# A change to a kernel

A Trainium2 kernel in raw Bass. Each change is traced through the code before it is run; then its result is given, and at the end why.

## The inputs

The reference program's inputs, by name, type and shape:

~~~text
dense_ctx: float32 [1024, 16]
ids: int32 [1024, 39]
tbl_0: float32 [1250, 16]
tbl_1: float32 [12500, 16]
tbl_2: float32 [125000, 16]
tbl_3: float32 [1000, 16]
tbl_4: float32 [125000, 16]
tbl_5: float32 [1250, 16]
tbl_6: float32 [125000, 16]
tbl_7: float32 [1250, 16]
tbl_8: float32 [125000, 16]
tbl_9: float32 [1000, 16]
tbl_10: float32 [125000, 16]
tbl_11: float32 [1250, 16]
tbl_12: float32 [125000, 16]
tbl_13: float32 [125000, 16]
tbl_14: float32 [1250, 16]
tbl_15: float32 [1250, 16]
tbl_16: float32 [125000, 16]
tbl_17: float32 [1000, 16]
tbl_18: float32 [125000, 16]
tbl_19: float32 [1000, 16]
tbl_20: float32 [12500, 16]
tbl_21: float32 [1000, 16]
tbl_22: float32 [1000, 16]
tbl_23: float32 [125000, 16]
tbl_24: float32 [1250, 16]
tbl_25: float32 [125000, 16]
tbl_26: float32 [125000, 16]
tbl_27: float32 [12500, 16]
tbl_28: float32 [1250, 16]
tbl_29: float32 [1000, 16]
tbl_30: float32 [1250, 16]
tbl_31: float32 [125000, 16]
tbl_32: float32 [125000, 16]
tbl_33: float32 [1250, 16]
tbl_34: float32 [1250, 16]
tbl_35: float32 [1000, 16]
tbl_36: float32 [12500, 16]
tbl_37: float32 [12500, 16]
tbl_38: float32 [1250, 16]
W_top1: float32 [208, 512]
b_top1: float32 [512]
W_top2: float32 [512, 256]
b_top2: float32 [256]
W_top3: float32 [256, 1]
L0_rec_W0: float32 [1521, 128]
L0_rec_W1: float32 [2496, 128]
~~~

## The kernel

This version passes the check below. Parts that the changes do not touch are left out, as marked.

~~~python
from contextlib import ExitStack
import numpy as np
import concourse.bass as bass
from concourse import mybir
ALU = mybir.AluOpType
ACT = mybir.ActivationFunctionType
AX = mybir.AxisListType
F32 = mybir.dt.float32
F32R = mybir.dt.float32r
BF16 = mybir.dt.bfloat16
I32 = mybir.dt.int32
P = 128
BATCH, FIELDS, DIM, MAPS = 1024, 39, 16, 128
NEXT = MAPS // 2
DENSE, TOP1, TOP2 = 16, 512, 256
BLOCKS = BATCH // P
QUARTERS = 4
TILES = BLOCKS * QUARTERS
DT = DIM // QUARTERS
BANK = 512
COLS = DT * P
PAIR = 2
# ... lines 23 to 26 left out
REST_AT = (0, 32, 64)
ROWS_R = REST_AT[-1] + REST
CH0 = FULL0 + 1
OWN = FULL0 - 1
PART = DIM - DT
# ... lines 32 to 37 stand in the diff
KR = LOW_AT + FPAD
TILE_EVENTS = "FVR0F0FV0HTVWFF"
FIRST_EVENTS = "FFR0F0FF0FKTWFF"
# ... lines 41 to 48 stand in the diff
XSEL = 2
SLOTS = 2
NSPLIT = 9
NLOW = 8
NPROD = 10
FILL_LEAD = 3
MULT_LEAD = 4
ACT_LEAD = 2
# ... lines 57 to 59 left out
LOW_LEAD = 1
# ... lines 61 to 64 left out
STORE_LAG = 3
# ... lines 66 to 69 left out
FIRST_FIELDS = 20
CUTS = 10
HOT_AT = (0, 1, 2, 3, 5)
# ... lines 73 to 84 stand in the diff
    found = []
    for q, events in enumerate(tiles):
        kinds = list(events)
# ... lines 88 to 96 left out
def plan():
    events, done = [], {}
    def add(kind, at):
        if kind in AHEAD and at >= TILES:
            return
        if kind in TOWER and at < 0:
            kind = "-"
        layer = layer_of(kind)
        if kind in "HKR":
# ... lines 106 to 110 left out
    for kind, tile in HEAD_EVENTS:
        add(kind, tile)
    for t in range(TILES):
        kinds = first_block()[t] if t < QUARTERS else block_events()[t % QUARTERS]
        for kind in kinds:
# ... lines 116 to 119 left out
    for kind, b in TAIL_EVENTS:
# ... lines 121 to 126 left out
    found = [[(r, two[c * P + r]) for r in range(P)] for c in range(FULL0)]
# ... lines 128 to 139 left out
def selections():
    sel = np.zeros((KR, CH0, P), np.float32)
# ... lines 142 to 155 left out
def build(nc, ids, tables, places_in, small_in, counts_in, sel_in, fold_in, w0a_in, w0b_in, w1_in, dense_in, top1_in, b1_in, top2_in, b2_in,
          top3_in, eye_in, out):
    events = plan()
    n_ev = len(events)
# ... lines 160 to 176 stand in the diff
    first, last, split_of = {}, {}, {}
# ... lines 178 to 183 stand in the diff
    def opens(e):
        return first[layer_of(events[e][0]), events[e][1]] == e
    def low_closes(tile):
        return split_of[tile] + LAG1 > last["1", tile]
    def closes(e):
        return last[layer_of(events[e][0]), events[e][1]] == e
    def prod(e):
        return (upto["steps1"][e] - 1) % NPROD
    def half(e):
# ... lines 193 to 200 stand in the diff
    with ExitStack() as ctx:
        def sb(name, shape, dt=F32):
            return ctx.enter_context(nc.sbuf_tensor(name, shape, dt))
        def sem(name):
            return ctx.enter_context(nc.semaphore(name))
        ids_now = sb("ids_now", [P, FIELDS], I32)
        ids_all = sb("ids_all", [P, BLOCKS, FIELDS], I32)
        rows = sb("rows", [P, FIELDS * DIM])
        rows_kept = sb("rows_kept", [P, DIM, FPAD])
        xrows = sb("xrows", [FPAD, XRING, COLS])
        xsel = sb("xsel", [KR, XSEL, COLS], F32R)
# ... lines 212 to 215 left out
        w0h = sb("w0h", [P, CH0, MAPS], F32R)
        w0l = sb("w0l", [P, CH0, MAPS], F32R)
        w1 = sb("w1", [P, CH1, MAPS])
        w1x = sb("w1x", [P, 2, MAPS], F32R)
        w1h = sb("w1h", [P, len(split_chunks), PAIR, MAPS], F32R)
        w1l = sb("w1l", [P, len(split_chunks), PAIR, MAPS], F32R)
        sel = sb("sel", [KR, CH0, P], F32R)
        fold = sb("fold", [P, CH0, FIELDS])
        eye = sb("eye", [P, P])
# ... lines 225 to 236 left out
        places = sb("places", [FIRST_FIELDS, P], I32)
        place_i = sb("place_i", [FIRST_FIELDS, P], I32)
        place_b = sb("place_b", [FIRST_FIELDS, P], BF16)
        eye_b = sb("eye_b", [FIRST_FIELDS, FIRST_FIELDS], BF16)
# ... lines 241 to 247 stand in the diff
        small = products[:, 2:6, :].rearrange("p n c -> p (n c)")[:, 0:FIRST_FIELDS * CUTS * DIM]
        hot = products[:, 6:9, :].rearrange("p n c -> p (n c)")[:, 0:FIRST_FIELDS * P]
# ... lines 250 to 256 stand in the diff
        all_loaded = sem("all_loaded")
        places_loaded = sem("places_loaded")
        small_loaded = sem("small_loaded")
        place_ready = sem("place_ready")
        cut_ready = sem("cut_ready")
        placed = sem("placed")
        hot_ready = sem("hot_ready")
        found = sem("found")
        masked_ready = sem("masked_ready")
        kept = sem("kept")
        own_ready = sem("own_ready")
        w_high = sem("w_high")
        w0_loaded = sem("w0_loaded")
# ... lines 270 to 277 stand in the diff
        dense_loaded = sem("dense_loaded")
        folded = sem("folded")
        w_ready = sem("w_ready")
# ... lines 281 to 287 stand in the diff
        rounded = sem("rounded")
        low_v = sem("low_v")
        low_w = sem("low_w")
        low_p = sem("low_p")
        split0_done = sem("split0_done")
# ... lines 293 to 321 left out
        def wait_low(engine, e, i):
            if events[e][0] in "HV":
                engine.wait_ge(low_p, through("low_p", e, i))
            elif events[e][0] in "KW":
                engine.wait_ge(low_w, through("low_w", e, i))
            else:
                engine.wait_ge(low_v, through("low_v", e, i))
        def wait_split(engine, e, i):
            if events[e][0] in LAYER0:
                engine.wait_ge(split0_done, through("splits0", e, i))
            else:
                engine.wait_ge(split1_done, through("splits1", e, i))
        def wait_read(engine, e, i):
            if events[e][0] == "F":
                engine.wait_ge(native_done, through("native", e, i))
            elif events[e][0] in "VW":
                wait_low(engine, e, i)
            else:
                wait_split(engine, e, i)
        def wait_halves(engine, e, i):
# ... lines 342 to 347 stand in the diff
            if e < head:
                return -1, -1, -1
            b, at = min((e - head) // per_block, BLOCKS), e - head
            at -= b * per_block
# ... lines 352 to 367 left out
        def _(sp):
            def spread_x(e, i):
                _, tile, c = events[e]
                was = user_before(e, "steps1", NPROD)
                if was is not None:
# ... lines 373 to 394 stand in the diff
                if kind_of(e - 1) == "M" and events[e - 1][1] + 1 < BLOCKS:
                    sp.wait_ge(filled, through("fills", e - 1, i))
                    load_dense(events[e - 1][1] + 1, i)
            sp.dma_start(ids_now[:], ids[0]).then_inc(ids_loaded, 16)
            sp.dma_start(places[:], places_in).then_inc(places_loaded, 16)
            sp.dma_start(counts[:], counts_in).then_inc(places_loaded, 16)
            sp.dma_start(eye[:], eye_in).then_inc(places_loaded, 16)
            sp.dma_start(small, small_in).then_inc(small_loaded, 16)
            sp.dma_start(stage_w0a, w0a_in).then_inc(w0_loaded, 16)
            sp.dma_start(stage_w0b, w0b_in).then_inc(w0_loaded, 16)
            sp.dma_start(fold[:], fold_in).then_inc(w0_loaded, 16)
            sp.dma_start(stage_sel, sel_in).then_inc(sel_loaded, 16)
            sp.dma_start(w1[:].rearrange("p c m -> p (c m)"), w1_in).then_inc(w1_loaded, 16)
            sp.dma_start(ids_all[:], ids.rearrange("b p f -> p b f")).then_inc(all_loaded, 16)
            sp.dma_start(top1[:], top1_in).then_inc(top_loaded, 16)
            sp.dma_start(top2[:], top2_in).then_inc(top_loaded, 16)
            sp.dma_start(top3[:], top3_in).then_inc(top_loaded, 16)
            sp.dma_start(b1[:], b1_in).then_inc(top_loaded, 16)
            sp.dma_start(b2[:], b2_in).then_inc(top_loaded, 16)
            sp.wait_ge(setup_v, 1)
            load_dense(0, 0)
            timeline(sp, slots_of)
            sp.wait_ge(y_ready, BLOCKS + 1)
            sp.dma_start(out, y_row[:, P:]).then_inc(stored, 16)
            sp.wait_ge(stored, 16)
        @block.gpsimd
        def _(pool):
# ... lines 422 to 428 stand in the diff
                    wait_split(pool, was, i)
                pool.wait_ge(rounded, through("rounds", e, i))
                pool.tensor_tensor(zl[:, lo(e), :], products[:, prod(e), :], zh[:, half(e), :].bitcast(F32),
                                   ALU.subtract).then_inc(low_p, 1)
            def low_last(e, i):
                was = user_before(e, "whole", NLOW)
                if was is not None:
                    wait_split(pool, was, i)
                pool.wait_ge(rounded, through("rounds", e, i))
                pool.tensor_tensor(zl[:, lo(e), 0:COLS], products[:, prod(e), COLS:WIDE],
                                   zh[:, half(e), 0:COLS].bitcast(F32), ALU.subtract).then_inc(low_p, 1)
# ... lines 440 to 446 stand in the diff
                    n, of = late.index(at), len(late) + len(free_slots(1, 0, GATHER_END))
                elif at in early and b + 1 < BLOCKS:
                    n, of = before + early.index(at), before + len(early)
                else:
                    return ()
# ... lines 452 to 460 stand in the diff
                    low1(e + LOWP_LEAD, i)
                if e < head or b >= BLOCKS:
                    return
                for f in gathers_at(b, at):
                    gather(f)
            pool.wait_ge(ids_loaded, 16)
            for f in range(FIRST_FIELDS, FIELDS):
# ... lines 468 to 498 stand in the diff
                dve.tensor_tensor(xsel[LOW_AT:KR, tile % XSEL, :], slot_of(e)[0:FPAD, 0, :],
                                  xsel[0:FPAD, tile % XSEL, :].bitcast(F32), ALU.subtract).then_inc(x_split, 1)
            def multiply(e, i):
                _, tile, _ = events[e]
                if opens(e):
                    dve.wait_ge(hid_ready, tile + 1 + i * QUARTERS)
                uses = sum(k in LAYER1 and prod(x) == prod(e) for x, (k, _, _) in enumerate(events[:e + 1]))
                dve.wait_ge(spread[prod(e)], 48 * uses + i * (48 * a_block["steps1"] // NPROD))
                to = products[:, prod(e), :].rearrange("p (a b) -> p a b", a=PAIR)
                dve.tensor_tensor(to, to, hid[:, tile % 2:tile % 2 + 1, :].to_broadcast([P, PAIR, COLS]),
                                  ALU.mult).then_inc(multiplied, 1)
            def low0(e, i):
                was = user_before(e, "whole", NLOW)
                if was is not None:
                    wait_split(dve, was, i)
                dve.wait_ge(squared, through("steps0", e, i))
                dve.tensor_tensor(zl[:, lo(e), :], slot_of(e).rearrange("p a b -> p (a b)"),
                                  zh[:, half(e), :].bitcast(F32), ALU.subtract).then_inc(low_v, 1)
            def low_rest(e, i):
                dve.wait_ge(squared, through("steps0", e, i))
                to = zh[REST_AT[2]:ROWS_R, half(e), 0:COLS]
                dve.tensor_tensor(to, slot_of(e)[REST_AT[2]:ROWS_R, 0, :], to.bitcast(F32),
                                  ALU.subtract).then_inc(low_v, 1)
            def low1(e, i):
                was = user_before(e, "whole", NLOW)
# ... lines 524 to 528 left out
            def low_last(e, i):
                was = user_before(e, "whole", NLOW)
# ... lines 531 to 540 left out
            def sum_last(which, feat, lo, b, i, ready, part, feats):
                dve.wait_ge(ready, QUARTERS * (b + 1) + i * QUARTERS)
                dve.wait_ge(part, 2 * (b + 1) + i * 2)
                if b > 0:
                    dve.wait_ge(filled, through("fills", first["M", b - 1], i))
                dve.tensor_reduce(feat[lo:P, :], maps[lo:P, which, PART:].rearrange("p d b -> p b d"), AX.X,
                                  ALU.add).then_inc(feats, 1)
            def sum_rest():
                tile = TILES - 1
                wait_split(dve, split_of[tile], 0)
                dve.wait_ge(native_done, through("native", last["1", tile], 0))
                dve.wait_ge(cur_part, 2 * BLOCKS)
                dve.wait_ge(filled, through("fills", first["M", BLOCKS - 2], 0))
                for d in range(DT):
                    if d > 0:
                        dve.wait_ge(last_sum, d)
                    ins = dve.scalar_tensor_tensor(feat_c[:], acc[tile % 2][:, d * P:(d + 1) * P], 0.0,
                                                   maps[:, 1, PART, :] if d == 0 else feat_c[:], ALU.max, ALU.add)
# ... lines 559 to 565 stand in the diff
                if kind_of(e + LOW_LEAD) == "W":
                    low1(e + LOW_LEAD, i)
                if kind_of(e + MULT_LEAD) in tuple(LAYER1):
# ... lines 569 to 578 stand in the diff
                if (q, at) in DIRECT_PARTS:
                    sum_part(0, NEXT, DIRECT_PARTS.index((q, at)), b, i, direct_ready, direct_part)
                if (q, at) == DIRECT_LAST:
                    sum_last(0, feat_d, NEXT, b, i, direct_ready, direct_part, direct_feats)
# ... lines 583 to 592 left out
            def keep(g):
                lo, hi = g * FOUNDS, min(FIRST_FIELDS, (g + 1) * FOUNDS)
                n = hi - lo
                dve.wait_ge(found, g + 1)
                dve.tensor_tensor(masked[:, g % 2, 0:n * CUTS * DIM].rearrange("p (f d) -> p f d", d=DIM),
                                  psum[:, FOUND_AT[g], 0:n * CUTS * DIM].rearrange("p (f d) -> p f d", d=DIM),
                                  cut_hot[:, lo:hi, :].rearrange("p f c -> p (f c)").unsqueeze(2)
                                  .to_broadcast([P, n * CUTS, DIM]), ALU.mult).then_inc(masked_ready, 1)
                dve.wait_ge(masked_ready, g + 1)
                dve.tensor_reduce(rows_kept[:, :, lo:hi].rearrange("p d f -> p f d"),
# ... lines 603 to 608 stand in the diff
            dve.wait_ge(place_ready, 1)
            dve.tensor_copy(place_b[:], place_i[:]).then_inc(place_ready, 1)
            dve.wait_ge(ids_loaded, 16)
            dve.tensor_scalar(cut_i[:], ids_now[:, 0:FIRST_FIELDS], 7, None,
                              ALU.logical_shift_right).then_inc(cut_ready, 1)
            dve.wait_ge(cut_ready, 1)
            dve.tensor_copy(cut[:], cut_i[:]).then_inc(cut_ready, 1)
            dve.wait_ge(cut_ready, 2)
            dve.tensor_tensor(cut_hot[:], cut[:].unsqueeze(2).to_broadcast([P, FIRST_FIELDS, CUTS]),
                              counts[:, 1:].unsqueeze(1).to_broadcast([P, FIRST_FIELDS, CUTS]),
                              ALU.is_equal).then_inc(cut_ready, 1)
            for n in range(len(HOT_AT)):
                place_hot(n)
# ... lines 622 to 633 stand in the diff
            rest_l = slice(REST_AT[1], REST_AT[1] + REST)
# ... lines 635 to 661 stand in the diff
                wait_halves(act, e, i)
                r, n = (ROWS_R, 1) if events[e][0] == "R" else (P, PAIR)
                src = slot_of(e)[0:r, 0:n, :].rearrange("p a b -> p (a b)")
                act.activation(zh[0:r, half(e), 0:n * COLS], src, ACT.Square).then_inc(high0_ready, 1)
                act.activation(src, src, ACT.Square).then_inc(squared, 1)
            def round_high(e, i):
                act.wait_ge(multiplied, through("steps1", e, i))
                wait_halves(act, e, i)
                act.copy(zh[:, half(e), :], products[:, prod(e), :]).then_inc(rounded, 1)
            def round_last(e, i):
                act.wait_ge(multiplied, through("steps1", e, i))
                wait_halves(act, e, i)
                act.copy(zh[:, half(e), 0:COLS], products[:, prod(e), COLS:WIDE]).then_inc(rounded, 1)
            def relu0(tile, i):
                a = acc[tile % 2]
                wait_split(act, last["0", tile], i)
                if tile >= 2:
                    act.wait_ge(multiplied, through("steps1", last["1", tile - 2], i))
# ... lines 680 to 690 left out
            def copy_y(e, b, i):
                at = (b + 1) * P + i * P
                to = y_row[:, at:at + P] if isinstance(i, int) else y_row[:, bass.ds(at, P)]
                act.copy(to, slot_of(e)[0:1, 1, 0:P]).then_inc(y_ready, 1)
            def tower_pieces(e):
                kind, b, _ = events[e]
# ... lines 697 to 710 left out
            def tower(e, i):
                kind, b, _ = events[e]
# ... lines 713 to 716 left out
                if kind == "M":
                    for m in range(TOP1 // P):
                        ins = act.activation(act1[:, m, :], slot_of(e)[:, 0, m * P:(m + 1) * P], ACT.Relu,
                                             bias=b1[:, m:m + 1])
                    ins.then_inc(top1_act, 1)
                    copy_y(e, b - 1, i)
                if kind == "N":
                    for m in range(TOP2 // P):
                        ins = act.activation(act2[:, m, :], slot_of(e)[:, 0, m * P:(m + 1) * P], ACT.Relu,
                                             bias=b2[:, m:m + 1])
                    ins.then_inc(top2_act, 1)
                if kind == "Y":
                    copy_y(e, b, i)
            def slots_of(e, i):
                for tile in range(TILES):
                    if last["0", tile] + RELU_LAG == e:
                        relu0(tile, i)
                if kind_of(e + TOWER_LEAD) in tuple(TOWER):
# ... lines 735 to 741 stand in the diff
                if kind_of(e + ROUND_LEAD) in ("V", "W"):
                    round_high(e + ROUND_LEAD, i)
                for tile in range(TILES):
                    if last["1", tile] + 1 == e and tile < TILES - 1:
# ... lines 746 to 749 left out
            act.copy(sel[:].rearrange("p s m -> p (s m)"), stage_sel).then_inc(sel_ready, 1)
            act.wait_ge(w1_loaded, 16)
            act.copy(w1x[:, 0, :], w1[:, HALF, :]).then_inc(w_high, 1)
            for n, c in enumerate(split_chunks):
                act.copy(w1h[:, n], w1[:, c:c + PAIR, :]).then_inc(w_high, 1)
            act.wait_ge(folded, 1)
            act.copy(stage_own, acc[0][0:FIELDS, 0:MAPS]).then_inc(own_ready, 1)
            act.wait_ge(own_ready, 1)
            act.copy(w0h[:].rearrange("p c m -> p (c m)"), stage_w0a).then_inc(w_high, 1)
# ... lines 759 to 762 left out
        def _(pe):
            def third_layer(e, b, i):
                pe.wait_ge(top2_act, b + 2 + i)
                for q in range(TOP2 // P):
                    ins = pe.matmul(slot_of(e)[0:1, 1, 0:P], top3[:, q:q + 1], act2[:, q, :],
                                    start=(q == 0), stop=(q == TOP2 // P - 1))
                return ins
            def fill_pieces(e):
                kind, b, _ = events[e]
                if kind == "M":
# ... lines 773 to 777 left out
                    pe.wait_ge(cur_feats, BLOCKS)
# ... lines 779 to 781 left out
                if kind == "N":
                    for q in range(TOP1 // P):
                        pe.wait_ge(last_act1, q + 1)
                        for m in range(TOP2 // P):
                            ins = pe.matmul(slot_of(e)[:, m, 0:P], top2[:, q, m * P:(m + 1) * P], act1[:, q, :],
                                            start=(q == 0), stop=(q == TOP1 // P - 1))
                            if q == TOP1 // P - 1:
                                ins.then_inc(last_top2, 1)
                if kind == "Y":
                    for q in range(TOP2 // P):
                        pe.wait_ge(last_act2, q + 1)
                        ins = pe.matmul(slot_of(e)[0:1, 1, 0:P], top3[:, q:q + 1], act2[:, q, :],
                                        start=(q == 0), stop=(q == TOP2 // P - 1))
# ... lines 795 to 805 stand in the diff
                        pe.wait_ge(y_ready, b + 1 + i)
                    else:
                        pe.wait_ge(top2_act, b + 2 + i)
                to = slot_of(e)
# ... lines 810 to 812 left out
                if kind == "M":
# ... lines 814 to 817 left out
                    for m in range(TOP1 // P):
                        for q, f in enumerate((feat_c, feat_d)):
                            ins = pe.matmul(to[:, 0, m * P:(m + 1) * P], top1[:, q, m * P:(m + 1) * P], f[:],
                                            start=(q == 0), stop=(q == 1))
                    ins.then_inc(filled, 1)
                    return
                if kind == "N":
                    pe.wait_ge(top1_act, tile + 1 + i)
                    for m in range(TOP2 // P):
                        for q in range(TOP1 // P):
                            ins = pe.matmul(to[:, 0, m * P:(m + 1) * P], top2[:, q, m * P:(m + 1) * P], act1[:, q, :],
# ... lines 829 to 848 stand in the diff
                kind, tile, _ = events[e]
                if opens(e) and kind in LAYER0 and tile >= 2:
                    pe.wait_ge(cur_ready, tile - 1 + i * QUARTERS)
                if opens(e) and kind in LAYER1:
                    pe.wait_ge(direct_ready, tile + 1 + i * QUARTERS)
            def native(e, i):
                kind, tile, c = events[e]
                wait_acc(e, i)
                pe.wait_ge(multiplied, through("steps1", e, i))
                chunks = range(PAIR if kind == "F" else 1)
                for n in chunks:
                    ins = pe.matmul(acc[tile % 2], w1[:, c + n, :], products[:, prod(e), n * COLS:(n + 1) * COLS],
                                    start=(opens(e) and n == 0),
                                    stop=(closes(e) and n == chunks[-1] and not low_closes(tile)))
# ... lines 863 to 873 stand in the diff
                for n in range(PAIR):
                    ins = pe.matmul(acc[tile % 2], w0h[:, c + n, :], zl[:, lo(e), n * COLS:(n + 1) * COLS],
                                    start=False, stop=(closes(e) and n == PAIR - 1))
                ins.then_inc(split0_done, 1)
            def rest0(e, i):
                _, tile, c = events[e]
# ... lines 880 to 886 stand in the diff
                pe.matmul(acc[tile % 2], w1x[:, 0, :], zh[:, half(e), 0:COLS], start=False, stop=False)
                pe.matmul(acc[tile % 2], w1x[:, 1, :], zl[:, lo(e), 0:COLS], start=False,
# ... lines 889 to 894 stand in the diff
                        pe.matmul(acc[tile % 2], w[:, split_chunks.index(c), n, :],
                                  zh[:, half(e), n * COLS:(n + 1) * COLS], start=False, stop=False)
            def low1(e, i):
                _, tile, c = events[e]
                wait_low(pe, e, i)
                for n in range(PAIR):
                    ins = pe.matmul(acc[tile % 2], w1h[:, split_chunks.index(c), n, :],
# ... lines 902 to 910 stand in the diff
                if kind_of(e) == "R":
                    rest0(e, i)
                if kind_of(e - LAG1) in ("H", "K"):
# ... lines 914 to 916 left out
                if kind_of(e) in ("F", "H", "K"):
                    native(e, i)
                if kind_of(e) == "0":
                    high0(e, i)
# ... lines 921 to 927 stand in the diff
            for f in range(FIRST_FIELDS):
                ins = pe.matmul(psum[:, HOT_AT[f // HOTS], f % HOTS * P:(f % HOTS + 1) * P],
                                eye_b[:, f:f + 1].to_broadcast([FIRST_FIELDS, P]), place_b[:], start=True, stop=True)
                if f % HOTS == HOTS - 1:
                    ins.then_inc(placed, 1)
            pe.wait_ge(small_loaded, 16)
            width = CUTS * DIM
            for f in range(FIRST_FIELDS):
                pe.wait_ge(hot_ready, f // HOTS + 1)
                ins = pe.matmul(psum[:, FOUND_AT[f // FOUNDS], f % FOUNDS * width:(f % FOUNDS + 1) * width],
                                hot[:, f * P:(f + 1) * P], small[:, f * width:(f + 1) * width], start=True, stop=True)
                if f % FOUNDS == FOUNDS - 1 or f == FIRST_FIELDS - 1:
                    ins.then_inc(found, 1)
            pe.wait_ge(setup_v, 3)
            for c in range(CH0):
                ins = pe.matmul(acc[0][0:FIELDS, 0:MAPS], fold[:, c, :], stage_w0a[:, c * MAPS:(c + 1) * MAPS],
# ... lines 944 to 952 stand in the diff
    import concourse.bacc as bacc
    from concourse.bass_utils import run_bass_kernel_spmd
    nc = bacc.Bacc("TRN2", target_bir_lowering=False, num_devices=1)
    arrays = {}
    def given(name, a):
        a = np.ascontiguousarray(a)
        arrays[name] = a
        return nc.dram_tensor(name, a.shape, mybir.dt.from_np(a.dtype), kind="ExternalInput").ap()
# ... lines 961 to 968 left out
    small = small.reshape(CUTS, P, FIRST_FIELDS, DIM).transpose(1, 2, 0, 3).reshape(P, -1)
    counts = np.concatenate([np.arange(P)[:, None], np.tile(np.arange(CUTS), (P, 1))], axis=1).astype(np.float32)
    ids = np.asarray(inputs["ids"])[:, order].reshape(BLOCKS, P, FIELDS)
    w0 = np.asarray(inputs["L0_rec_W0"]).reshape(FIELDS, FIELDS, MAPS)[order][:, order].reshape(-1, MAPS)
# ... lines 973 to 980 stand in the diff
    top1[:, 0] = t1[NEXT:NEXT + MAPS]
    top1[NEXT:, 1] = t1[0:NEXT]
    top1[0:DENSE, 1] = t1[NEXT + MAPS:]
    args = [
# ... lines 985 to 1001 left out
        nc.dram_tensor("y_dram", (1, BATCH), F32, kind="ExternalOutput").ap(),
# ... lines 1003 to 1006 left out
~~~

## The check

Each version is built for the chip and then run in the instruction-level simulator with its race detector on. The run must end, and the outputs must be finite and agree with the reference within bounds. A version can fail by a data race, a semaphore race, a deadlock, NaN or inf, wrong values, a read of memory that it has not written, or a refusal by the build. The simulator fills memory that was never written with NaN and refuses most reads of bytes that still belong to an earlier tile.

## Change 1, to the kernel above

~~~diff
--- before.py
+++ after.py
@@ -32,6 +32,7 @@
 CH1 = -(-FIELDS // 2)
 FPAD = 2 * CH1
 HALF = CH1 - 1
+TWICE = FPAD - 3
 QUARTER = P // 4
 SPREADS = ((QUARTER, NEXT, 0), (0, QUARTER, 1), (P - QUARTER, QUARTER, 1))
 LOW_AT = 64
@@ -41,8 +42,10 @@
 FIRST_TILES = 2
 TOWER_AT = {1: (12, "M"), 2: (13, "N")}
 AHEAD = {"F": 0, "H": 0, "K": 0, "V": 0, "W": 0, "0": 1, "R": 1, "T": 2}
+TRANSPOSED = "TQ"
 LAYER0, LAYER1, SPLIT1, WHOLE, TOWER = "0R", "FHKVW", "HKVW", "0HKVW", "MNY"
-HEAD_EVENTS = [("T", 0), ("R", 0), ("0", 0), ("0", 0), ("0", 0), ("T", 1)] + [("-", None)] * 3
+HEAD_EVENTS = [("Q", 0), ("0", 0), ("T", 0), ("0", 0), ("R", 0), ("0", 0), ("T", 1)] + [("-", None)] * 3
+HEAD_SLOTS = (0, 1, 0, 2, 1, 0, 1)
 TAIL_EVENTS = [("-", None)] * 6 + [(k, BLOCKS - 1) for k in TOWER]
 RING = 4
 XRING = 2
@@ -73,12 +76,14 @@
 HOTS = FIRST_FIELDS // len(HOT_AT)
 FOUND_AT = (6, 7, 0, 1, 2, 3, 5)
 FOUNDS = -(-FIRST_FIELDS // len(FOUND_AT))
-LAY_OUT_AT = (27, 34)
-GATHER_AT = (30, 54)
+LAY_OUT_AT = {27: (0,), 34: (1, 2)}
+GATHER_AT = {30: 0, 54: 2}
 GATHER_END = 30
-FIELD_PARTS = ((0, FIRST_FIELDS), (FIRST_FIELDS, FIELDS))
-AWAKE = 48
-AWAKE_AT = {-2: 7, 0: 5}
+FIELD_PARTS = ((0, FIRST_FIELDS), (FIRST_FIELDS, 33), (33, FIELDS))
+EARLY = 2
+EARLY_ROWS = 32
+AWAKE = 30
+AWAKE_AT = {-2: 7, 1: 5}
 def layer_of(kind):
     return "1" if kind in LAYER1 else "0" if kind in LAYER0 else kind
 def with_tower(tiles):
@@ -160,17 +165,19 @@
     head = len(HEAD_EVENTS)
     per_block = sum(map(len, block_events()))
     block_at = [head + per_block * b for b in range(BLOCKS)]
-    counted = {"fills": "T" + LAYER0 + TOWER, "slots": "T" + LAYER0 + TOWER, "copies": "T", "steps0": LAYER0,
+    counted = {"fills": TRANSPOSED + LAYER0 + TOWER, "slots": TRANSPOSED + LAYER0 + TOWER, "copies": TRANSPOSED,
+               "selected": TRANSPOSED, "steps0": LAYER0,
                "splits": LAYER0 + SPLIT1, "whole": WHOLE, "splits0": LAYER0, "splits1": SPLIT1, "steps1": LAYER1,
                "native": "FHK", "rounds": SPLIT1, "low_v": "0R", "low_w": "KW", "low_p": "HV"}
     upto = {}
     for name, kinds in counted.items():
         n, upto[name] = 0, []
-        for kind, _, _ in events:
-            n += kind in kinds
+        for kind, tile, _ in events:
+            n += kind in kinds and not (name == "copies" and (kind, tile) == ("T", 0))
             upto[name].append(n)
     a_block = {name: to[block_at[2]] - to[block_at[1]] for name, to in upto.items()}
-    assert not (a_block["slots"] % SLOTS or a_block["splits"] % NSPLIT or a_block["steps1"] % NPROD or a_block["whole"] % NLOW)
+    assert len(FIELD_PARTS) == 3 and not (a_block["slots"] % SLOTS or a_block["splits"] % NSPLIT or a_block["steps1"] % NPROD or a_block["whole"] % NLOW)
+    first_split = next(e for e, event in enumerate(events) if event[0] in "VW")
     split_chunks = sorted({c for kind, _, c in events if kind in "VW"})
     def through(name, e, i):
         return upto[name][e] + i * a_block[name]
@@ -178,6 +185,7 @@
     for e, (kind, tile, c) in enumerate(events):
         layer = layer_of(kind)
         first.setdefault((layer, tile), e)
+        first.setdefault((kind, tile), e)
         last[layer, tile] = e
         if kind in SPLIT1:
             split_of[tile] = e
@@ -193,8 +201,24 @@
         return (upto["splits"][e] - 1) % NSPLIT
     def lo(e):
         return (upto["whole"][e] - 1) % NLOW
+    def slot_no(e):
+        n = upto["slots"][e]
+        return HEAD_SLOTS[n - 1] if n <= len(HEAD_SLOTS) else n % SLOTS
     def slot_of(e):
-        return slot[(upto["slots"][e] - 1) % SLOTS]
+        return slot[slot_no(e)]
+    def slot_user_before(e):
+        users = [x for x in range(e) if events[x][0] in counted["slots"] and slot_no(x) == slot_no(e)]
+        return users[-1] if users else None
+    def xbuf(e):
+        return (upto["selected"][e] - 1) % XSEL
+    def rows_for(e):
+        kind, tile, c = events[e]
+        return first["Q", 0] if tile == 0 and c < EARLY * PAIR else first["T", tile]
+    def last_reader(e):
+        return max(x for x, event in enumerate(events) if event[0] in LAYER0 and event[1] == events[e][1]
+                   and rows_for(x) == e)
+    def stores(tile):
+        return 16 * (tile // RING + 1 + (tile % RING == 0))
     def user_before(e, name, back):
         n = upto[name][e] - back
         return None if n < 1 else upto[name].index(n)
@@ -241,7 +265,7 @@
         cut_i = sb("cut_i", [P, FIRST_FIELDS], I32)
         cut = sb("cut", [P, FIRST_FIELDS])
         cut_hot = sb("cut_hot", [P, FIRST_FIELDS, CUTS])
-        x_dram = nc.dram_tensor("x_dram", (RING, 2, CH1, COLS), F32, kind="Internal").ap()
+        x_dram = nc.dram_tensor("x_dram", (RING, FPAD, COLS), F32, kind="Internal").ap()
         stage_sel = maps[:].rearrange("p a d b -> p (a d b)")[0:KR, 0:CH0 * P]
         stage_w0a = products[:, 1, 0:CH0 * MAPS]
         stage_w0b = products[:, 0, 0:CH0 * MAPS]
@@ -250,7 +274,7 @@
         masked = products[:, 9, :].rearrange("p (a c) -> p a c", a=2)[:, :, 0:FOUNDS * CUTS * DIM]
         stage_own = stage_w0a[0:FIELDS, OWN * MAPS:(OWN + 1) * MAPS]
         psum = ctx.enter_context(nc.psum_tensor("psum", [P, 8, BANK], F32))
-        slot = [psum[:, PAIR * s:PAIR * s + PAIR, :] for s in range(SLOTS)]
+        slot = [psum[:, at:at + PAIR, :] for at in (0, PAIR, 6)]
         acc = [psum[:, 4 + s, :] for s in range(2)]
         hid = psum[:, 6:8, :]
         ids_loaded = sem("ids_loaded")
@@ -270,8 +294,8 @@
         w1_loaded = sem("w1_loaded")
         sel_loaded = sem("sel_loaded")
         top_loaded = sem("top_loaded")
-        gathered = [sem(f"gathered{n}") for n in range(2)]
-        laid_out = [sem(f"laid_out{n}") for n in range(2)]
+        gathered = [sem(f"gathered{n}") for n in range(3)]
+        laid_out = [sem(f"laid_out{n}") for n in range(3)]
         setup_v = sem("setup_v")
         spread = [sem(f"spread{n}") for n in range(NPROD)]
         x_stored = [sem(f"x_stored{n}") for n in range(RING)]
@@ -281,7 +305,10 @@
         sel_ready = sem("sel_ready")
         filled = sem("filled")
         copied = sem("copied")
+        x_ready = sem("x_ready")
         x_split = sem("x_split")
+        late_rows = sem("late_rows")
+        w1_low = sem("w1_low")
         high0_ready = sem("high0_ready")
         squared = sem("squared")
         multiplied = sem("multiplied")
@@ -342,6 +369,8 @@
             was = user_before(e, "splits", NSPLIT)
             if was is not None:
                 wait_split(engine, was, i)
+        def part_of(f):
+            return next(n for n, (lo, hi) in enumerate(FIELD_PARTS) if lo <= f < hi)
         def kind_of(e):
             return events[e][0] if 0 <= e < n_ev else None
         def tile_slot(e):
@@ -373,22 +402,30 @@
                     wait_read(sp, was, i)
                 if opens(e) and tile == 0:
                     sp.wait_ge(x_stored[0], 16)
+                if tile == 0 and 2 * (c + PAIR) > EARLY_ROWS:
+                    sp.wait_ge(x_stored[0], stores(0))
                 for at, n, h in SPREADS:
                     if at == P - QUARTER and closes(e) and tile + 1 < TILES:
-                        sp.wait_ge(x_stored[(tile + 1) % RING], 16 * ((tile + 1) // RING + 1) + i * 16)
-                    src = x_dram[tile % RING, h, c:c + PAIR, :]
+                        sp.wait_ge(x_stored[(tile + 1) % RING], stores(tile + 1) + i * 16)
+                    src = x_dram[tile % RING, 2 * c + PAIR * h:2 * c + PAIR * h + PAIR, :]
                     sp.dma_start(products[at:at + n, prod(e), :].rearrange("p (n c) -> p n c", n=PAIR),
                                  src.partition_broadcast(n)).then_inc(spread[prod(e)], 16)
             def store_x(e, i):
-                tile = events[e][1]
-                sp.wait_ge(copied, through("copies", e, i))
-                sp.dma_start(x_dram[tile % RING].rearrange("h n c -> (h n) c"),
-                             xrows[:, tile % XRING, :]).then_inc(x_stored[tile % RING], 16)
+                kind, tile, _ = events[e]
+                lo, hi = (0, EARLY_ROWS) if kind == "Q" else (EARLY_ROWS if tile == 0 else 0, FPAD)
+                if (kind, tile) == ("T", 0):
+                    sp.wait_ge(late_rows, 1)
+                else:
+                    sp.wait_ge(copied, through("copies", e, i))
+                sp.dma_start(x_dram[tile % RING, lo:hi, :],
+                             xrows[lo:hi, tile % XRING, :]).then_inc(x_stored[tile % RING], 16)
             def load_dense(b, i):
                 src = dense_in[b] if isinstance(i, int) else dense_in[bass.ds(b + i, 1)].rearrange("a d n -> (a d) n")
                 sp.dma_start(feat_d[0:DENSE, :], src).then_inc(dense_loaded, 16)
             def slots_of(e, i):
-                if kind_of(e - STORE_LAG) == "T":
+                if e - 2 * STORE_LAG == first["T", 0]:
+                    store_x(first["T", 0], i)
+                if kind_of(e - STORE_LAG) in tuple(TRANSPOSED) and e - STORE_LAG != first["T", 0]:
                     store_x(e - STORE_LAG, i)
                 if kind_of(e + SPREAD_LEAD) in tuple(LAYER1):
                     spread_x(e + SPREAD_LEAD, i)
@@ -422,7 +459,7 @@
             def gather(f):
                 pool.indirect_dma_start(rows[:, f * DIM:(f + 1) * DIM], None, tables[f],
                                         bass.IndirectOffsetOnAxis(ap=ids_now[:, f:f + 1],
-                                                                  axis=0)).then_inc(gathered[f >= FIRST_FIELDS], 16)
+                                                                  axis=0)).then_inc(gathered[part_of(f)], 16)
             def low1(e, i):
                 was = user_before(e, "whole", NLOW)
                 if was is not None:
@@ -440,7 +477,7 @@
             def free_slots(b, lo, hi):
                 return [at for at in range(lo, hi) if kind_of(block_at[b] + at + LOWP_LEAD) not in ("H", "V")]
             def gathers_at(b, at):
-                late = free_slots(1, GATHER_AT[0], per_block)
+                late = free_slots(1, min(GATHER_AT), per_block)
                 early = free_slots(min(b, 1), 0, GATHER_END)
                 before = 0 if b == 0 else len(late)
                 if at in late and b + 2 < BLOCKS:
@@ -452,9 +489,8 @@
                 return range(FIELDS * n // of, FIELDS * (n + 1) // of)
             def slots_of(e, i):
                 b, at = place_of(e)
-                for part in range(2):
-                    if e >= head and at == GATHER_AT[part] and b + 2 < BLOCKS:
-                        pool.wait_ge(laid_out[part], b + 2 + i)
+                if e >= head and at in GATHER_AT and b + 2 < BLOCKS:
+                    pool.wait_ge(laid_out[GATHER_AT[at]], b + 2 + i)
                 if kind_of(e + LOWP_LEAD) == "H":
                     low_last(e + LOWP_LEAD, i)
                 if kind_of(e + LOWP_LEAD) == "V":
@@ -468,31 +504,45 @@
                 gather(f)
             pool.wait_ge(laid_out[0], 1)
             pool.wait_ge(laid_out[1], 1)
+            pool.wait_ge(laid_out[2], 1)
+            for n, c in enumerate(split_chunks):
+                pool.wait_ge(w_high, n + 2)
+                pool.tensor_tensor(w1l[:, n], w1[:, c:c + PAIR, :], w1h[:, n].bitcast(F32),
+                                   ALU.subtract).then_inc(w1_low, 1)
             timeline(pool, slots_of)
         @block.vector
         def _(dve):
             rows_df = rows[:].rearrange("p (f d) -> p d f", d=DIM)
-            def lay_out(b, part, i):
-                lo, hi = FIELD_PARTS[part]
-                here = b == 0 and part == 0
+            def lay_out(b, parts, i):
+                lo, hi = FIELD_PARTS[parts[0]][0], FIELD_PARTS[parts[-1]][1]
+                here = b == 0 and lo == 0
                 if here:
                     dve.wait_ge(kept, len(FOUND_AT))
-                else:
-                    dve.wait_ge(gathered[part], 16 * (hi - lo) * (b + part) + i * (16 * (hi - lo)))
+                for part in parts:
+                    n = 16 * (FIELD_PARTS[part][1] - FIELD_PARTS[part][0])
+                    if not here:
+                        dve.wait_ge(gathered[part], n * (b + (part > 0)) + i * n)
                 if b > 0:
                     dve.wait_ge(filled, through("fills", first["T", QUARTERS * b - 1], i))
                 if b + 1 < BLOCKS:
                     at = (b + 1) * FIELDS + lo + i * FIELDS
                     flat = ids_all[:].rearrange("p b f -> p (b f)")
-                    dve.tensor_copy(ids_now[:, lo:hi], flat[:, at:at + hi - lo] if isinstance(i, int) else
-                                    flat[:, bass.ds(at, hi - lo)])
+                    ins = dve.tensor_copy(ids_now[:, lo:hi], flat[:, at:at + hi - lo] if isinstance(i, int) else
+                                          flat[:, bass.ds(at, hi - lo)])
                 if here:
-                    dve.tensor_copy(rows_kept[:, :, FIELDS:FPAD],
-                                    rows_kept[:, :, HALF:HALF + 1]).then_inc(laid_out[part], 1)
+                    ins.then_inc(laid_out[0], 1)
                     return
-                if lo <= HALF < hi:
-                    dve.tensor_copy(rows_kept[:, :, FIELDS:FPAD], rows_df[:, :, HALF:HALF + 1])
-                dve.tensor_copy(rows_kept[:, :, lo:hi], rows_df[:, :, lo:hi]).then_inc(laid_out[part], 1)
+                if lo <= TWICE < hi:
+                    dve.tensor_copy(rows_kept[:, :, FIELDS:FPAD], rows_df[:, :, TWICE:TWICE + 1])
+                dve.tensor_copy(rows_kept[:, :, lo:hi], rows_df[:, :, lo:hi]).then_inc(laid_out[parts[-1]], 1)
+            def split_x(e, i):
+                kind, tile, _ = events[e]
+                dve.wait_ge(x_ready, through("selected", e, i))
+                dve.tensor_tensor(xsel[LOW_AT:KR, xbuf(e), :], slot_of(e)[0:FPAD, 0, :],
+                                  xsel[0:FPAD, xbuf(e), :].bitcast(F32), ALU.subtract).then_inc(x_split, 1)
+                if (kind, tile) == ("T", 0):
+                    dve.tensor_copy(xrows[EARLY_ROWS:FPAD, 0, :],
+                                    slot_of(e)[EARLY_ROWS:FPAD, 0, :]).then_inc(late_rows, 1)
             def split_x(e, i):
                 tile = events[e][1]
                 dve.wait_ge(copied, through("copies", e, i))
@@ -559,7 +609,9 @@
                     ins.then_inc(cur_feats if d == DT - 1 else last_sum, 1)
             def slots_of(e, i):
                 b, at = place_of(e)
-                if kind_of(e + LOW_LEAD) == "R":
+                if e == first["R", 0]:
+                    low_rest(e, i)
+                if kind_of(e + LOW_LEAD) == "R" and e + LOW_LEAD != first["R", 0]:
                     low_rest(e + LOW_LEAD, i)
                 if kind_of(e + LOW_LEAD) == "K":
                     low_last(e + LOW_LEAD, i)
@@ -569,10 +621,12 @@
                     multiply(e + MULT_LEAD, i)
                 if kind_of(e + LOW0_LEAD) == "0":
                     low0(e + LOW0_LEAD, i)
-                if kind_of(e + LOW_LEAD) == "T":
+                if kind_of(e + LOW_LEAD) in tuple(TRANSPOSED):
                     split_x(e + LOW_LEAD, i)
                 if e >= head and at in LAY_OUT_AT and b + 1 < BLOCKS:
-                    lay_out(b + 1, LAY_OUT_AT.index(at), i)
+                    lay_out(b + 1, LAY_OUT_AT[at], i)
+                if e == 0:
+                    lay_out(0, (2,), 0)
                 sums(e, i)
             def sums(e, i):
                 b, q, at = tile_slot(e)
@@ -603,6 +657,7 @@
                                   masked[:, g % 2, 0:n * CUTS * DIM].rearrange("p (f c d) -> p f d c", f=n, d=DIM),
                                   AX.X, ALU.add).then_inc(kept, 1)
             dve.memset(feat_d[0:NEXT, :], 0.0).then_inc(setup_v, 1)
+            dve.memset(rows_kept[:, :, FIELD_PARTS[2][0]:FPAD], 0.0)
             dve.wait_ge(places_loaded, 48)
             dve.tensor_copy(eye_b[:], eye[0:FIRST_FIELDS, 0:FIRST_FIELDS])
             dve.tensor_scalar(place_i[:], places[:], P - 1, None, ALU.bitwise_and).then_inc(place_ready, 1)
@@ -622,12 +677,13 @@
             dve.memset(act2[:], 0.0).then_inc(top2_act, 1)
             dve.memset(xsel[:].bitcast(F32), 0.0)
             dve.memset(w1x[NEXT:P, 1, :].bitcast(F32), 0.0)
+            dve.wait_ge(cut_ready, 3)
+            keep(0)
             dve.wait_ge(w0_loaded, 48)
             dve.tensor_tensor(stage_w0a, stage_w0a, stage_w0b, ALU.add).then_inc(setup_v, 1)
             dve.wait_ge(setup_v, 2)
             dve.tensor_scalar(stage_w0a, stage_w0a, 0.5, None, ALU.mult).then_inc(setup_v, 1)
-            dve.wait_ge(cut_ready, 3)
-            for g in range(len(FOUND_AT)):
+            for g in range(1, len(FOUND_AT)):
                 keep(g)
             w0h_flat = w0h[:].rearrange("p c m -> p (c m)")
             w0l_flat = w0l[:].rearrange("p c m -> p (c m)")
@@ -635,27 +691,27 @@
             dve.wait_ge(w1_loaded, 16)
             dve.tensor_copy(w1x[0:NEXT, 1, :], w1[0:NEXT, HALF, :])
             dve.wait_ge(w_high, len(split_chunks) + 2)
-            for n, c in enumerate(split_chunks):
-                dve.tensor_tensor(w1l[:, n], w1[:, c:c + PAIR, :], w1h[:, n].bitcast(F32), ALU.subtract)
             dve.tensor_tensor(w1x[NEXT:P, 0, :], w1[NEXT:P, HALF, :], w1x[NEXT:P, 0, :].bitcast(F32), ALU.subtract)
             dve.tensor_tensor(w0l_flat, stage_w0a, w0h_flat.bitcast(F32), ALU.subtract).then_inc(setup_v, 1)
             dve.wait_ge(setup_v, 4)
             dve.tensor_copy(w0h[rest_l, FULL0, :], w0l[rest_l, FULL0, :].bitcast(F32)).then_inc(w_ready, 1)
             dve.wait_ge(all_loaded, 16)
-            lay_out(0, 0, 0)
-            lay_out(0, 1, 0)
+            lay_out(0, (0,), 0)
+            lay_out(0, (1,), 0)
             timeline(dve, slots_of)
         @block.scalar
         def _(act):
             def copy_out(e, i):
-                tile = events[e][1]
+                kind, tile, _ = events[e]
                 act.wait_ge(filled, through("fills", e, i))
-                if tile >= XSEL:
-                    act.wait_ge(filled, through("fills", last["0", tile - XSEL], i))
-                act.copy(xsel[0:FPAD, tile % XSEL, :], slot_of(e)[0:FPAD, 0, :])
+                was = user_before(e, "selected", XSEL)
+                if was is not None:
+                    act.wait_ge(filled, through("fills", last_reader(was), i))
+                act.copy(xsel[0:FPAD, xbuf(e), :], slot_of(e)[0:FPAD, 0, :]).then_inc(x_ready, 1)
+                if (kind, tile) == ("T", 0):
+                    return
                 if tile >= XRING:
-                    n = (tile - XRING) // RING + 1
-                    act.wait_ge(x_stored[(tile - XRING) % RING], 16 * n + i * 16)
+                    act.wait_ge(x_stored[(tile - XRING) % RING], stores(tile - XRING) + i * 16)
                 act.copy(xrows[:, tile % XRING, :], slot_of(e)[0:FPAD, 0, :]).then_inc(copied, 1)
             def square(e, i):
                 act.wait_ge(filled, through("fills", e, i))
@@ -735,7 +791,7 @@
                     tower(e + TOWER_LEAD, i)
                 if kind_of(e + ACT_LEAD) in tuple(LAYER0):
                     square(e + ACT_LEAD, i)
-                if kind_of(e + ACT_LEAD) == "T":
+                if kind_of(e + ACT_LEAD) in tuple(TRANSPOSED):
                     copy_out(e + ACT_LEAD, i)
                 if kind_of(e + ROUND_LEAD) in ("H", "K"):
                     round_last(e + ROUND_LEAD, i)
@@ -795,11 +851,15 @@
                     ins.then_inc(last_top3, 1)
             def fill(e, i):
                 kind, tile, c = events[e]
-                was = user_before(e, "slots", SLOTS)
+                was = slot_user_before(e)
                 if was is not None:
                     of, b = events[was][:2]
-                    if of == "T":
-                        pe.wait_ge(x_split, through("copies", was, i))
+                    if of in TRANSPOSED:
+                        pe.wait_ge(x_split, through("selected", was, i))
+                        if was == first["T", 0]:
+                            pe.wait_ge(late_rows, 1)
+                        else:
+                            pe.wait_ge(copied, through("copies", was, i))
                     elif of in LAYER0:
                         wait_low(pe, was, i)
                     elif of == "M":
@@ -829,20 +889,22 @@
                                             start=(q == 0), stop=(q == TOP1 // P - 1))
                     ins.then_inc(filled, 1)
                     return
-                if kind == "T":
+                if kind in TRANSPOSED:
                     pe.wait_ge(laid_out[0], tile // QUARTERS + 1 + i)
-                    pe.wait_ge(laid_out[1], tile // QUARTERS + 1 + i)
+                    if kind == "Q":
+                        pe.wait_ge(laid_out[1], 1)
+                    else:
+                        pe.wait_ge(laid_out[2], tile // QUARTERS + 1 + i)
                     flat = rows_kept[:].rearrange("p d f -> p (d f)")
                     for d in range(DT):
                         at, n = (tile % QUARTERS * DT + d) * FPAD, 2 * FPAD if d == 0 else FPAD
                         ins = pe.transpose(to[0:n, 0, d * P:(d + 1) * P], flat[:, at:at + n], eye[:])
                     ins.then_inc(filled, 1)
                     return
-                if opens(e):
-                    pe.wait_ge(x_split, through("copies", first["T", tile], i))
+                pe.wait_ge(x_split, through("selected", rows_for(e), i))
                 for n in range(1 if kind == "R" else PAIR):
                     r = ROWS_R if kind == "R" else P
-                    ins = pe.matmul(to[0:r, n, :], sel[:, c + n, 0:r], xsel[:, tile % XSEL, :],
+                    ins = pe.matmul(to[0:r, n, :], sel[:, c + n, 0:r], xsel[:, xbuf(rows_for(e)), :],
                                     start=True, stop=True)
                 ins.then_inc(filled, 1)
             def wait_acc(e, i):
@@ -863,11 +925,13 @@
                 ins.then_inc(native_done, 1)
             def high0(e, i):
                 _, tile, c = events[e]
+                if e == first["0", 0]:
+                    pe.wait_ge(w_ready, 1)
                 pe.wait_ge(high0_ready, through("steps0", e, i))
                 for n in range(PAIR):
                     for w in (w0h, w0l):
                         pe.matmul(acc[tile % 2], w[:, c + n, :], zh[:, half(e), n * COLS:(n + 1) * COLS],
-                                  start=False, stop=False)
+                                  start=(opens(e) and n == 0 and w is w0h), stop=False)
             def low0(e, i):
                 _, tile, c = events[e]
                 wait_low(pe, e, i)
@@ -880,7 +944,7 @@
                 wait_acc(e, i)
                 wait_low(pe, e, i)
                 pe.matmul(acc[tile % 2], w0h[0:ROWS_R, c, :], zh[0:ROWS_R, half(e), 0:COLS],
-                          start=True, stop=False).then_inc(split0_done, 1)
+                          start=opens(e), stop=False).then_inc(split0_done, 1)
             def last1(e, i):
                 tile = events[e][1]
                 wait_low(pe, e, i)
@@ -889,6 +953,8 @@
                           stop=False).then_inc(split1_done, 1)
             def high1(e, i):
                 _, tile, c = events[e]
+                if e == first_split:
+                    pe.wait_ge(w1_low, len(split_chunks))
                 pe.wait_ge(rounded, through("rounds", e, i))
                 for n in range(PAIR):
                     for w in (w1h, w1l):
@@ -902,9 +968,9 @@
                                     zl[:, lo(e), n * COLS:(n + 1) * COLS], start=False,
                                     stop=(low_closes(tile) and e == split_of[tile] and n == PAIR - 1))
                 ins.then_inc(split1_done, 1)
-            def stay_awake(times):
+            def stay_awake(times, to):
                 for _ in range(times):
-                    pe.matmul(hid[:, 1, 0:P], eye[:], eye[:], start=True, stop=True)
+                    pe.matmul(to, eye[:], eye[:], start=True, stop=True)
             def slots_of(e, i):
                 if kind_of(e - LAG0) == "0":
                     low0(e - LAG0, i)
@@ -921,7 +987,7 @@
                 if kind_of(e) in ("V", "W"):
                     high1(e, i)
                 if e in AWAKE_AT:
-                    stay_awake(AWAKE_AT[e])
+                    stay_awake(AWAKE_AT[e], acc[1][:, 0:P])
                 if kind_of(e + FILL_LEAD) in tuple("T" + LAYER0 + TOWER):
                     fill(e + FILL_LEAD, i)
             pe.wait_ge(place_ready, 2)
@@ -944,9 +1010,8 @@
                                 start=(c == 0), stop=(c == CH0 - 1))
             ins.then_inc(folded, 1)
             pe.wait_ge(kept, FOUND_AT.index(7) + 1)
-            stay_awake(AWAKE)
+            stay_awake(AWAKE, hid[:, 1, 0:P])
             pe.wait_ge(sel_ready, 1)
-            pe.wait_ge(w_ready, 1)
             pe.wait_ge(top_loaded, 5 * 16)
             timeline(pe, slots_of)
 def kernel(**inputs):
@@ -973,8 +1038,9 @@
     w1 = np.asarray(inputs["L0_rec_W1"]).reshape(FIELDS, NEXT, MAPS)[order].reshape(-1, MAPS)
     a, b = weight_rows()
     p = np.arange(P)[:, None]
-    field = np.arange(CH1)[None, :] + CH1 * (np.abs(2 * p + 1 - P) > NEXT)
-    field[field >= FIELDS] = HALF
+    chunk = np.arange(CH1)[None, :]
+    field = 2 * PAIR * (chunk // PAIR) + chunk % PAIR + PAIR * (np.abs(2 * p + 1 - P) > NEXT)
+    field[field >= FIELDS] = TWICE
     w1_at = field * NEXT + p % NEXT
     t1 = np.asarray(inputs["W_top1"])
     top1 = np.zeros((P, 2, TOP1), t1.dtype)
~~~

### Trace

1. Hunks in order.
   - Constants: `TWICE` = 37; `TRANSPOSED = "TQ"`; the head becomes Q,0,T,0,R,0,T over slots `HEAD_SLOTS`; three field parts; `AWAKE` 30; `AWAKE_AT` {-2, 1}.
   - Counters: `selected` counts T and Q; `copies` leaves out (T,0); new helpers `slot_no`, `xbuf`, `rows_for`, `last_reader`, `stores`.
   - Memory: `x_dram` is flattened to (RING, FPAD, COLS); a third slot at banks 6 and 7.
   - Semaphores: `gathered` and `laid_out` become three each; new `x_ready`, `late_rows`, `w1_low`.
   - SP: `spread_x` uses `stores`; the store of (T,0) waits on `late_rows`.
   - Pool: gathers per part, and `w1l` is now made there.
   - DVE: `lay_out` takes a tuple; a new `split_x` is inserted; first `low_rest` moved; dispatch on TRANSPOSED; `rows_kept` memset; `keep(0)` moved.
   - ACT: `copy_out` uses `xbuf`, increments `x_ready` and skips `xrows` for (T,0); dispatch on TRANSPOSED.
   - PE: `fill` waits and its Q branch; start flags in `high0` and `rest0`; `w_ready` and `w1_low` waits; `stay_awake` takes a target.
   - Host: the order of `field` and `w1_at`.

2. Counters. With the head Q0, 0, T0, 0, R0, 0, T1 as events 0 to 6, `fills` runs 1,2,3,4,5,6,7. `selected` is 1 at Q, 2 at T0 and 3 at T1. `copies` is 1 at Q, 1 at T0 and 2 at T1. `xbuf` gives 0, 1, 0. `slot_no` gives 0,1,0,2,1,0,1. `first` gains kind keys; (`"Q"`,0), (`"T"`,0) and (`"R"`,0) all exist, so the lookups find them.

3. DRAM layout. `field` for chunk pair c is 2c, 2c+1 in the inner half and 2c+2, 2c+3 in the outer, matching `2 * c + PAIR * h`. The final chunk pair, c=18, reaches rows 36 to 39, and FPAD is 40. Row 39 is a copy of field 37 (`TWICE`), and `field >= FIELDS` maps to 37. These agree. Part 2 is fields 33 to 38, which contains 37, so the copy is made in that part.

4. Memset of `rows_kept[:, :, 33:40]`. It lets Q transpose before part 2 has landed. `keep` fills columns 0 to 19, `lay_out(0, (1,), 0)` fills 20 to 32, and the memset covers the rest. No column Q reads is left unwritten. The memset precedes the `laid_out` increments on the same strict FIFO queue, and later DVE waits stand between them.

5. Who issues the Q fill? Its body exists: `if kind in TRANSPOSED:` with `if kind == "Q": pe.wait_ge(laid_out[1], 1)`. The caller in the PE `slots_of` is printed as unchanged context: `if kind_of(e + FILL_LEAD) in tuple("T" + LAYER0 + TOWER):`. That tuple is T,0,R,M,N,Y. At e = -3 the kind is Q, so the call is skipped. Could another printed branch take it? The others handle `0`, `R`, `F/H/K`, `V/W` and lagged lows, while `fill_pieces` handles tower kinds. The three hidden lines 914 to 916 start under the lag test `kind_of(e - LAG1) in ("H", "K")` and hold only lagged work, too late for an initial transpose. Q is therefore never filled.

6. The effect on PE. At e = -2 `fill(1)` is issued. `slot_user_before(1)` is None because slot 1 is new. Then `pe.wait_ge(x_split, through("selected", rows_for(e), i))` has `rows_for` = Q for c=0, so it needs `x_split >= 1`.

7. The effect on ACT. Its dispatch does include Q: at e = -2 (`ACT_LEAD` 2) `copy_out(0)` runs `act.wait_ge(filled, 1)`. Every printed `filled` increment is in PE's `fill`, and the first one, for event 1, stands behind the wait of step 6. ACT therefore never reaches the copy, and `x_ready` and `copied` stay 0.

8. The effect on DVE. At e = -1 (`LOW_LEAD` 1) `split_x(0)` is called. The new definition would wait `x_ready >= 1`, but the old `def split_x(e, i):` with `dve.wait_ge(copied, through("copies", e, i))` still stands after it, and Python binds the later one. It waits `copied >= 1`. Either version depends on ACT. The cycle is PE on `x_split`, DVE on `copied`, ACT on `filled`, then PE again.

9. The shadowed `split_x` alone. The later body has no `then_inc(late_rows, 1)`, and no printed line outside the shadowed body increments `late_rows`. Even with Q filled, `fill(5)` into slot 0 follows T0 there and runs `pe.wait_ge(late_rows, 1)`; SP's `store_x` of (T,0) waits on it too. Both would stop. Before that, the old body for T0 waits `copied >= 1`, already met by Q, and reads slot 0 with nothing ordering it after T0's transposes. With Q unfilled, execution does not get there.

10. Is there an unordered access before the stop? At e = -2 the PE also runs `stay_awake(7, acc[1][:, 0:P])` on bank 5. PE has waited for `kept >= 2`, `sel_ready` and `top_loaded`. Bank 5 is `FOUND_AT[6]`, read by `keep(6)`. The skipped Q fill would have waited `laid_out[0] >= 1`, which comes after `kept` 7; without it nothing printed orders these writes after that read. The removed `w_ready` wait had also covered this. The skill's PSUM page warns that a TensorE write and a VectorE read of one bank and quadrant at once are an error. So a real unordered pair exists. How near in time they fall depends on 30 warm-up matmuls and the top-weight loads against six `keep` rounds.

11. The other new operands. Pool's `w1l` subtract uses SBUF operands only, legal for an engine that cannot touch PSUM. It waits `w_high >= n + 2`, matching the ACT order `w1x` then `w1h[n]`. The `w1_low` wait precedes the first V or W use. For layer 0, `start=(opens(e) and n == 0 and w is w0h)` clears the bank once before the later adds, and `rest0` with `start=opens(e)` joins the group for tile 0. These close.

12. Weighing. The three-engine cycle holds on every schedule: no engine can supply the first `filled`. The missing `late_rows` increment is a second certain stop further on. The bank 5 pair is the main rival, since those matmuls stand just before the blocked fill. The certain fault is ranked first, so the forecast is a hang at the start of the timeline, with a data race reported first as the alternative.

Verdict before the run: it deadlocks (chance of passing: 2 in 100).

### Result

The version failed with a data race.

~~~text
PsumBankConflict: PSUM bank conflict (core 0): PE WRITE(psum) and the earlier DVE READ(psum) both use PSUM bank 5, partitions 0-31, and nothing orders them: the earlier instruction is DVE instruction #31 and engine PE is only synchronized with DVE instructions through #22.
Prior Instruction I-1575 : DVE TensorTensor wait:S[found]>=7 out=[dt.float32@products_set+9216:[[10240, 128], [1, 320]]] in=[dt.float32@psum_set+2560:[[4096, 128], [1, 320]], dt.float32@cut_hot_set+180:[[200, 128], [1, 20], [0, 16]]] op=AluOpType.mult  update:S[masked_ready]++1
Current Instruction I-3454 :  PE Matmult wait:S[top_loaded]>=80 out=[dt.float32@psum_set+2560:[[4096, 128], [1, 128]]] in=[dt.float32@eye_set:[[128, 128], [1, 128]], dt.float32@eye_set:[[128, 128], [1, 128]]] start_tensor_calc=True stop_tensor_calc=True tile_size=(128, 128) tile_position=(0, 0) 
~~~

## Trying a fix

Step 10 found this: PE's Matmult I-3454 is `stay_awake(7, acc[1][:, 0:P])`, and DVE #31, I-1575, is the `keep(6)` read of bank 5 after `found` 7. Steps 5 and 9 name the printed places mended: the dispatch without Q, whose fill carries `laid_out`, and the shadowing `split_x`.

~~~diff
--- before.py
+++ after.py
@@ -538,5 +538,8 @@
             def split_x(e, i):
                 kind, tile, _ = events[e]
-                dve.wait_ge(x_ready, through("selected", e, i))
+                if (kind, tile) == ("T", 0):
+                    dve.wait_ge(x_ready, through("selected", e, i))
+                else:
+                    dve.wait_ge(copied, through("copies", e, i))
                 dve.tensor_tensor(xsel[LOW_AT:KR, xbuf(e), :], slot_of(e)[0:FPAD, 0, :],
                                   xsel[0:FPAD, xbuf(e), :].bitcast(F32), ALU.subtract).then_inc(x_split, 1)
@@ -544,9 +547,4 @@
                     dve.tensor_copy(xrows[EARLY_ROWS:FPAD, 0, :],
                                     slot_of(e)[EARLY_ROWS:FPAD, 0, :]).then_inc(late_rows, 1)
-            def split_x(e, i):
-                tile = events[e][1]
-                dve.wait_ge(copied, through("copies", e, i))
-                dve.tensor_tensor(xsel[LOW_AT:KR, tile % XSEL, :], slot_of(e)[0:FPAD, 0, :],
-                                  xsel[0:FPAD, tile % XSEL, :].bitcast(F32), ALU.subtract).then_inc(x_split, 1)
             def multiply(e, i):
                 _, tile, _ = events[e]
@@ -989,5 +987,5 @@
                 if e in AWAKE_AT:
                     stay_awake(AWAKE_AT[e], acc[1][:, 0:P])
-                if kind_of(e + FILL_LEAD) in tuple("T" + LAYER0 + TOWER):
+                if kind_of(e + FILL_LEAD) in tuple(TRANSPOSED + LAYER0 + TOWER):
                     fill(e + FILL_LEAD, i)
             pe.wait_ge(place_ready, 2)
~~~

Q's fill at e = -3 waits `laid_out[0]`, which follows `kept` 7, so bank 5 is free at e = -2. Its `filled` starts ACT and DVE, and the surviving `split_x` supplies `late_rows`. Waiting on `copied` except for (T,0) keeps DVE off a slot that ACT still reads for `xrows`. The remaining risk is the left-out leads, lags and chunk order: head counts assume that `low_v` and `split0_done` rise in event order. Chance of passing: 77 in 100.

The patched version passed the check.

The run confirms that the patched version passes the check; it was not run on a chip. The fill of Q cures the bank 5 fault and keeps the change. For every transposed event except (T,0), the `copied` wait orders `split_x` after ACT's `xrows` copy, as the code before the change did. With `x_ready` alone, DVE and ACT could read one PSUM bank at once. No run tested that hunk alone. The forecast's risk from leads, lags and chunk order rests on left-out lines.

## Why change 1 failed

What decides is order, not distance in time: two engines use one bank in the same partitions and nothing orders them. The PSUM page of the Trainium skill calls an overlapping TensorE write and VectorE read an error with wrong data.

Before the change these matmuls wrote `hid[:, 1, 0:P]`, bank 7, and `w_ready`, incremented by DVE after every `keep`, was waited for first. The change moved them to bank 5 and took that wait from in front of them. Q's fill, whose `laid_out[0]` wait would have replaced it, was never dispatched.

On a chip. Matmuls landing before the read would also overwrite columns 0 to 127 of found values. A chip is exposed whenever timing allows.

The trace in hindsight. Step 12 went wrong. Step 10 had the exact pair, but gave weight to the time gap: "How near in time they fall depends on 30 warm-up matmuls". The message speaks of an "earlier" DVE read and still objects, so missing order is enough and overlap in time is not needed. Step 10 also miscounted: after `kept` 2 five rounds remain, `keep(2)` to `keep(6)`, not six.

Step 12 then ranked the hang first as certain. The printed `slots_of` puts `stay_awake` at e = -2 before `fill` in the same slot, and the first blocking `x_split` wait lies inside that fill. `keep(6)` also precedes DVE's timeline. Both accesses are reached before the cycle blocks PE or DVE, so the race is equally certain and met first.

The cycle of steps 5 to 8 follows from the code, but no run showed it. The patched version lacks it, since Q is filled. The missing `late_rows` increment of step 9 is also gone: the second `split_x` is deleted, so the body with `then_inc(late_rows, 1)` is the one bound. Step 9 also left out that the old body uses `tile % XSEL`, 0, for T0, where `xbuf` gives 1.

To carry over. When a new event kind is added and old waits are removed in its favour, check that every dispatch test admits the kind, and list what its waits were to order. If the same omission gives both an unordered bank access and a hang, compare their program order: if both accesses come before their engines' blocking waits, the pair is reported first, however far apart in time it runs.
